# A change to a kernel

A Trainium2 kernel in Tile for eight cores. Each change is traced through the code before it is run; then its result is given, and at the end why.

## The inputs

From the reference program:

~~~python
kernel_name = 'mk_xattn_ffn_d1_seqx_r4_d366f7'
~~~

The reference program's inputs, by name, type and shape, before any split over the cores:

~~~text
x: bfloat16 [2, 1024, 256]
ctx_1024: bfloat16 [2, 77, 256]
L0_xattn_ln_m_g: bfloat16 [256]
L0_xattn_ln_m_b: bfloat16 [256]
L0_xattn_ln_l_g: bfloat16 [256]
L0_xattn_ln_l_b: bfloat16 [256]
L0_xattn_Wq: bfloat16 [256, 1024]
L0_xattn_Wkv: bfloat16 [256, 2048]
L0_xattn_Wout: bfloat16 [1024, 256]
L0_ffn_group_centroids: bfloat16 [8, 256]
L0_ffn_expert_centroids: bfloat16 [32, 256]
L0_ffn_bias: bfloat16 [32]
L0_ffn_wg: bfloat16 [32, 256, 512]
L0_ffn_wu: bfloat16 [32, 256, 512]
L0_ffn_wd: bfloat16 [32, 512, 256]
L0_ffn_sg: bfloat16 [256, 512]
L0_ffn_su: bfloat16 [256, 512]
L0_ffn_sd: bfloat16 [512, 256]
~~~

## The kernel

This version passes the check below.

~~~python
from concourse import mybir
import concourse.bass as bass
BF = mybir.dt.bfloat16
F16 = mybir.dt.float16
F32 = mybir.dt.float32
I32 = mybir.dt.int32
U32 = mybir.dt.uint32
ALU = mybir.AluOpType
ACT = mybir.ActivationFunctionType
AX = mybir.AxisListType
RG = [list(range(8))]
EPS = 1e-5
ALL = ("core_a", "core_b", "hbm")
NK = 1101
CAP = 320
def input_shard_spec():
    return {
        "x": (None, ALL, None),
        "L0_xattn_Wq": (None, ALL),
        "L0_ffn_wg": (ALL, None, None),
        "L0_ffn_wu": (ALL, None, None),
        "L0_ffn_wd": (ALL, None, None),
    }
def kernel(tc, ins, outs):
    nc = tc.nc
    out = outs[0]
    x = ins["x"]
    ctx = ins["ctx_1024"]
    PSUM = bass.MemoryType.PSUM
    with (
        tc.sbuf_pool(name="cst", bufs=1) as cst,
        tc.sbuf_pool(name="big", bufs=1) as big,
        tc.sbuf_pool(name="wk", bufs=3) as wk,
        tc.sbuf_pool(name="sm", bufs=4) as sm,
        tc.tile_pool(name="dr", bufs=1, space=bass.MemoryType.DRAM) as dr,
        tc.tile_pool(name="psS", bufs=2, space=PSUM) as psS,
        tc.tile_pool(name="psO", bufs=1, space=PSUM) as psO,
        tc.tile_pool(name="psM", bufs=2, space=PSUM) as psM,
    ):
        xs = big.tile([128, 2, 256], BF, name="xs")
        for b in range(2):
            (nc.sync, nc.scalar)[b].dma_start(out=xs[:, b, :], in_=x[b])
        pid = nc.sync.partition_id()
        xc = [big.tile([77, 256], BF, name=f"xc{b}") for b in range(2)]
        wq = big.tile([128, 2, 128], BF, name="wq")
        wk_ = big.tile([128, 2, 128], BF, name="wk_")
        wv = big.tile([128, 2, 128], BF, name="wv")
        wkv = ins["L0_xattn_Wkv"]
        gbb = cst.tile([128, 4, 2], BF, name="gbb")
        GB = ["ln_l_g", "ln_l_b", "ln_m_g", "ln_m_b"]
        for i in range(2):
            nc.scalar.dma_start(out=gbb[:, i, :], in_=ins["L0_xattn_" + GB[i]].rearrange("(c p) -> p c", p=128))
        nc.sync.dma_start(out=wk_[:], in_=wkv[:, bass.ds(pid * 128, 128)].rearrange("(c p) f -> p c f", p=128))
        nc.scalar.dma_start(out=wq[:], in_=ins["L0_xattn_Wq"].rearrange("(c p) f -> p c f", p=128))
        nc.sync.dma_start(out=wv[:], in_=wkv[:, bass.ds(pid * 128 + 1024, 128)].rearrange("(c p) f -> p c f", p=128))
        for b in range(2):
            nc.sync.dma_start(out=xc[b][:], in_=ctx[b])
        for i in range(2, 4):
            nc.sync.dma_start(out=gbb[:, i, :], in_=ins["L0_xattn_" + GB[i]].rearrange("(c p) -> p c", p=128))
        cen = cst.tile([40, 256], BF, name="cen")
        nc.sync.dma_start(out=cen[0:8, :], in_=ins["L0_ffn_group_centroids"][:, :])
        nc.sync.dma_start(out=cen[8:40, :], in_=ins["L0_ffn_expert_centroids"][:, :])
        biasb = cst.tile([128, 32], BF, name="biasb")
        nc.sync.dma_start(out=biasb[:], in_=ins["L0_ffn_bias"][:].unsqueeze(0).to_broadcast([128, 32]))
        wo = big.tile([128, 8, 256], BF, name="wo")
        sg = big.tile([128, 2, 512], BF, name="sg")
        su = big.tile([128, 2, 512], BF, name="su")
        sd = big.tile([128, 4, 256], BF, name="sd")
        wg = big.tile([128, 4, 2, 512], BF, name="wg")
        wu = big.tile([128, 4, 2, 512], BF, name="wu")
        wd = big.tile([128, 4, 4, 256], BF, name="wd")
        def bulk():
            loads = []
            loads.append(nc.sync.dma_start(out=wo[:], in_=ins["L0_xattn_Wout"].rearrange("(c p) f -> p c f", p=128)))
            loads.append(nc.sync.dma_start(out=sg[:], in_=ins["L0_ffn_sg"].rearrange("(c p) f -> p c f", p=128)))
            loads.append(nc.sync.dma_start(out=su[:], in_=ins["L0_ffn_su"].rearrange("(c p) f -> p c f", p=128)))
            loads.append(nc.sync.dma_start(out=sd[:], in_=ins["L0_ffn_sd"].rearrange("(c p) f -> p c f", p=128)))
            for e in range(4):
                loads.append(nc.sync.dma_start(out=wg[:, e], in_=ins["L0_ffn_wg"][e].rearrange("(c p) f -> p c f", p=128)))
                loads.append(nc.sync.dma_start(out=wu[:, e], in_=ins["L0_ffn_wu"][e].rearrange("(c p) f -> p c f", p=128)))
                loads.append(nc.sync.dma_start(out=wd[:, e], in_=ins["L0_ffn_wd"][e].rearrange("(c p) f -> p c f", p=128)))
            for d in loads:
                tc.add_manual_dep(d.ins, lead_end.ins.name, mybir.DependencyInfo(mybir.DependencyClass.Sync, mybir.DependencyReason.DATA), reason="behind the token exchange")
        warm = cst.tile([128, 512], BF, name="warm")
        nc.vector.memset(warm[:], 1.0)
        ones_b = warm[:, 0:128]
        onesf = cst.tile([128, 128], F32, name="onesf")
        nc.gpsimd.memset(onesf[:], 1.0)
        nhalf = cst.tile([128, 16], F32, name="nhalf")
        nc.vector.memset(nhalf[:], -0.5)
        idb = cst.tile([128, 128], BF, name="idb")
        nc.gpsimd.affine_select(out=idb[:], in_=ones_b, compare_op=ALU.is_equal, fill=0.0, base=0, pattern=[[-1, 128]], channel_multiplier=1)
        idf = cst.tile([128, 128], F32, name="idf")
        nc.gpsimd.affine_select(out=idf[:], in_=onesf[:], compare_op=ALU.is_equal, fill=0.0, base=0, pattern=[[-1, 128]], channel_multiplier=1)
        ut = cst.tile([128, 128], BF, name="ut")
        nc.gpsimd.affine_select(out=ut[:], in_=ones_b, compare_op=ALU.is_gt, fill=0.0, base=0, pattern=[[1, 128]], channel_multiplier=-1)
        actw = cst.tile([128, 1], F32, name="actw")
        nc.scalar.activation(out=actw[:], in_=nhalf[:, 0:1], func=ACT.Exp)
        tokf = cst.tile([128, 16], F32, name="tokf")
        iop = cst.tile([128, 320, 8], F16, name="iop")
        trash = cst.tile([128, 3], F32, name="trash")
        msk = cst.tile([128, 4, 8], F32, name="msk")
        val = [cst.tile([128, 4, 8, 3], F32, name=f"val{b}") for b in range(2)]
        part = dr.tile([2048 + 384, 256], BF, name="part")
        zt = big.tile([128, 2048], BF, name="zt")
        def moe_consts():
            nc.gpsimd.iota(tokf[:], [[128, 16]], base=0, channel_multiplier=1, allow_small_or_imprecise_dtypes=True)
            nc.gpsimd.iota(iop[:], [[1, 320], [0, 8]], base=0, channel_multiplier=0, allow_small_or_imprecise_dtypes=True)
            nc.gpsimd.iota(trash[:], [[128, 3]], base=2048, channel_multiplier=1, allow_small_or_imprecise_dtypes=True)
            nc.gpsimd.memset(msk[:], 1.0)
            nc.gpsimd.memset(msk[:, :, 0:1], 0.0)
            for b in range(2):
                nc.gpsimd.memset(val[b][:], 1.0)
                for e in range(4):
                    nc.gpsimd.tensor_copy(val[b][:, e, :, 0], tokf[:, b * 8:b * 8 + 8])
            nc.gpsimd.memset(zt[:], 0.0)
            nc.gpsimd.memset(alt[:], 0.0)
            for i in range(2):
                nc.sync.dma_start(out=part[i * 1024:(i + 1) * 1024, :].rearrange("(p a) f -> p (a f)", p=128), in_=zt[:])
            nc.sync.dma_start(out=part[2048:2432, :].rearrange("(p a) f -> p (a f)", p=128), in_=zt[:, 0:768])
        lt = [big.tile([128, 2, 128], BF, name=f"lt{b}") for b in range(2)]
        latT = [big.tile([128, 8, 2, 128], BF, name=f"latT{b}") for b in range(2)]
        oA = [big.tile([128, 8, 128], BF, name=f"oA{b}") for b in range(2)]
        xS = [big.tile([128, 8, 256], BF, name=f"xS{b}") for b in range(2)]
        gl = [big.tile([128, 8, 4], F32, name=f"gl{b}") for b in range(2)]
        ev = [big.tile([128, 8, 256], BF, name=f"ev{b}") for b in range(2)]
        fa = [big.tile([128, 8, 256], BF, name=f"fa{b}") for b in range(2)]
        landing = [t[:] for ts in (latT, oA, xS, gl, ev, fa) for t in ts]
        meet = tc.collective(replica_groups=RG, shared_outs=landing, sems=len(landing))
        cc = meet.__enter__()
        slots_left = list(cc.sems)
        def xchg(dst, src, **kw):
            sem = slots_left.pop(0)
            inc = cc.remote_dma_broadcast_einops(dst, src, remote_sem=sem, **kw)
            cc.wait_inc(sem, inc, acquire=[dst])
        latC = [big.tile([128, 2, 77], BF, name=f"latC{b}") for b in range(2)]
        qTa = big.tile([128, 2048], BF, name="qTa")
        kTa = big.tile([128, 2 * NK], BF, name="kTa")
        vsa = big.tile([128, 2, 9, 2, 65], BF, name="vsa")
        qT = [qTa[:, b * 1024:b * 1024 + 1024] for b in range(2)]
        kT = [kTa[:, b * NK:b * NK + NK] for b in range(2)]
        vs = [vsa[:, b] for b in range(2)]
        for b in range(2):
            nc.gpsimd.memset(vs[b][:, :, :, 64:65], 1.0)
        gb = cst.tile([128, 4, 2], F32, name="gb")
        nc.vector.tensor_copy(gb[:, 0:2], gbb[:, 0:2])
        class Norm:
            def __init__(self, xsrc, nt, np_, c1, c0, tag):
                self.a = (xsrc, np_, c1, c0)
                self.st = sm.tile([128, 4, 6], F32, name="st" + tag)
                self.mv = sm.tile([128, 4, 2], F32, name="mv" + tag)
                self.vv = sm.tile([128, 4], F32, name="vv" + tag)
                self.rs = sm.tile([128, 4], F32, name="rs" + tag)
            def stat(self, *ts):
                xsrc, n, c1, c0 = self.a
                for t in ts:
                    nc.vector.bn_stats(out=self.st[:n, t], in_=xsrc(t))
            def rstd(self, t0, t1):
                xsrc, n, c1, c0 = self.a
                for t in range(t0, t1):
                    nc.vector.bn_aggr(out=self.mv[:n, t], in_=self.st[:n, t])
                nc.vector.tensor_scalar(out=self.vv[:n, t0:t1], in0=self.mv[:n, t0:t1, 1], scalar1=c1, scalar2=c0, op0=ALU.mult, op1=ALU.add)
                nc.gpsimd.tensor_tensor(out=self.rs[:n, t0:t1], in0=self.vv[:n, t0:t1], in1=nhalf[:n, t0:t1], op=ALU.pow)
            def zed(self, t):
                xsrc, n, c1, c0 = self.a
                z = wk.tile([128, 256], BF, name="z", bufs=6)
                nc.vector.tensor_scalar(out=z[:n], in0=xsrc(t), scalar1=self.mv[:n, t, 0:1], scalar2=self.rs[:n, t:t + 1], op0=ALU.subtract, op1=ALU.mult)
                return z
        def flip(pt, z, np_=128):
            for h in range(2):
                nc.tensor.transpose(pt[:, h, 0:np_], z[:np_, h * 128:(h + 1) * 128], idb[:np_, :np_])
        def aff(eng, dst, src, i0, h):
            if eng is nc.scalar:
                nc.scalar.activation(out=dst, in_=src, func=ACT.Identity, scale=gb[:, i0, h:h + 1], bias=gb[:, i0 + 1, h:h + 1])
            else:
                nc.vector.tensor_scalar(out=dst, in0=src, scalar1=gb[:, i0, h:h + 1], scalar2=gb[:, i0 + 1, h:h + 1], op0=ALU.mult, op1=ALU.add)
        def bank(tag):
            if tag == "pm":
                return psM.tile([128, 512], F32, name="pm", tag="pm")
            return psO.tile([128, 512], F32, name="pj", tag=tag)
        def qk_mm(b, w, g, tag="pm"):
            pp = bank(tag)
            for h in range(2):
                nc.tensor.matmul(pp[:], lhsT=w[:, h, :], rhs=latT[b][:, 4 * g:4 * g + 4, h, :], start=(h == 0), stop=(h == 1))
            return pp
        def q_cp(eng, b, g, pp):
            (nc.scalar.copy if eng is nc.scalar else nc.vector.tensor_copy)(out=qT[b][:, 512 * g:512 * g + 512], in_=pp[:])
        def k_cp(b, g, pp):
            return nc.vector.tensor_copy(kT[b][:, 512 * g:512 * g + 512], pp[:])
        def v_mm(b, g, tag="pm"):
            pv = bank(tag)
            for t in range(4):
                for h in range(2):
                    nc.tensor.matmul(pv[:, t * 128:(t + 1) * 128], lhsT=latT[b][:, g * 4 + t, h, :], rhs=wv[:, h, :], start=(h == 0), stop=(h == 1))
            return pv
        def v_cp(b, g, pv):
            nc.vector.tensor_copy(vs[b][:, g * 4:g * 4 + 4, :, 0:64], pv[:].rearrange("p (t h d) -> p t h d", t=4, h=2))
        def c_lat(b, z):
            pt = psM.tile([128, 2, 512], BF, name="pm", tag="pm")
            flip(pt, z, 77)
            for h in range(2):
                aff(nc.vector, latC[b][:, h, :], pt[:, h, 0:77], 2, h)
        def c_kv(b):
            pp = psM.tile([128, 512], F32, name="pm", tag="pm")
            for h in range(2):
                nc.tensor.matmul(pp[:, 0:77], lhsT=wk_[:, h, :], rhs=latC[b][:, h, :], start=(h == 0), stop=(h == 1))
            pv = psM.tile([128, 512], F32, name="pm", tag="pm")
            for h in range(2):
                nc.tensor.matmul(pv[:77, 0:128], lhsT=latC[b][:, h, :], rhs=wv[:, h, :], start=(h == 0), stop=(h == 1))
            nc.vector.tensor_copy(kT[b][:, 1024:NK], pp[:, 0:77])
            nc.vector.tensor_copy(vs[b][:77, 8, :, 0:64], pv[:77, 0:128].rearrange("p (h d) -> p h d", h=2))
        def warm_pe(n, pool=None):
            if pool is psS:
                fill = psS.tile([128, 2, 512], F32, name="ps")[:, 0, :]
            else:
                fill = psO.tile([128, 512], F32, name="fill", tag="po1")[:]
            for i in range(n):
                nc.tensor.matmul(fill, lhsT=warm[:, 0:128], rhs=warm[:], start=True, stop=True)
        nrm = [Norm(lambda t, b=b: xs[:, b, :], 1, 128, 1.0 + EPS, EPS * EPS, f"x{b}") for b in range(2)]
        nrc = [Norm(lambda t, b=b: xc[b][:], 1, 77, 1.0, EPS, f"c{b}") for b in range(2)]
        def lead():
            for b in range(2):
                nrm[b].stat(0)
                nrm[b].rstd(0, 1)
            for b in range(2):
                z = nrm[b].zed(0)
                for h in range(2):
                    pt = psM.tile([128, 128], BF, name="pt", tag="pm") if h == 0 else psO.tile([128, 128], BF, name="pt", tag="po0")
                    nc.tensor.transpose(pt[:], z[:, h * 128:(h + 1) * 128], idb[:])
                    aff((nc.vector, nc.scalar)[h], lt[b][:, h, :], pt[:], 0, h)
                warm_pe((2, 10)[b])
                xchg(latT[b][:], lt[b][:], repeat="R p h f -> S p R h f")
            for b in range(2):
                nrc[b].stat(0)
                nrc[b].rstd(0, 1)
            nc.vector.tensor_copy(gb[:, 2:4], gbb[:, 2:4])
            pk = qk_mm(0, wk_, 0)
            pq = qk_mm(0, wq, 0)
            pk1 = qk_mm(0, wk_, 1, "po0")
            k_cp(0, 0, pk)
            q_cp(nc.scalar, 0, 0, pq)
            return k_cp(0, 1, pk1)
        def rest0():
            v_cp(0, 0, v_mm(0, 0, "po1"))
            yield
            v_cp(0, 1, v_mm(0, 1))
            zc = nrc[0].zed(0)
            yield
            c_lat(0, zc)
            yield
            c_kv(0)
            yield
            q_cp(nc.vector, 0, 1, qk_mm(0, wq, 1))
            yield
        def prep1():
            for g in range(2):
                k_cp(1, g, qk_mm(1, wk_, g))
                yield
                q_cp(nc.vector, 1, g, qk_mm(1, wq, g))
                if g == 1:
                    zc = nrc[1].zed(0)
                yield
            c_lat(1, zc)
            yield
            c_kv(1)
            yield
            for g in range(2):
                v_cp(1, g, v_mm(1, g))
                yield
        hb = cst.tile([128, 2], BF, name="hb")
        nc.gpsimd.memset(hb[:], 0.0)
        nc.gpsimd.memset(hb[0:64, 0:1], 1.0)
        nc.gpsimd.memset(hb[64:128, 1:2], 1.0)
        mx = cst.tile([128, 6], F32, name="mx")
        nc.gpsimd.memset(mx[:], 0.0)
        keep = cst.tile([128, 1], F32, name="keep")
        nc.gpsimd.memset(keep[:], 1.0)
        alt = big.tile([128, 2048], BF, name="alt")
        scr = big.tile([128, 2 * (NK + 1024)], BF, name="scr")
        flag = cst.tile([1, 1], I32, name="flag")
        SAFE = (8.0 * 60.0) ** 2
        def guard():
            sq = {}
            for b in range(2):
                for n, (t, w) in ((0, (kT[b], NK)), (1, (qT[b], 1024)))[::1 - 2 * b]:
                    sq[b, n] = scr[:, b * (NK + 1024) + n * NK:][:, 0:w]
                    for lo in range(0, w, 512):
                        hi = min(lo + 512, w)
                        nc.gpsimd.tensor_tensor(out=sq[b, n][:, lo:hi], in0=t[:, lo:hi], in1=t[:, lo:hi], op=ALU.mult)
                    yield
            for b in range(2):
                pn = psM.tile([128, 17, 2], F32, name="pm", tag="pm")
                for n in range(2):
                    for t in range(8):
                        nc.tensor.matmul(pn[:, n * 8 + t, :], lhsT=sq[b, n][:, t * 128:t * 128 + 128], rhs=hb[:], start=True, stop=True)
                nc.tensor.matmul(pn[:77, 16, :], lhsT=sq[b, 0][:, 1024:NK], rhs=hb[:], start=True, stop=True)
                nc.vector.tensor_reduce(out=mx[:, b * 2:b * 2 + 2], in_=pn[:, 0:16, :].rearrange("p (n t) h -> p n (t h)", n=2), axis=AX.X, op=ALU.max)
                nc.vector.tensor_reduce(out=mx[:77, 4 + b:5 + b], in_=pn[:77, 16, :], axis=AX.X, op=ALU.max)
                yield
            m2 = sm.tile([128, 2], BF, name="m2")
            nc.vector.tensor_reduce(out=m2[:, 0:1], in_=mx[:, 0:6:2], axis=AX.X, op=ALU.max)
            nc.vector.tensor_reduce(out=m2[:, 1:2], in_=mx[:, 1:4:2], axis=AX.X, op=ALU.max)
            mk = sm.tile([128, 1], BF, name="mk")
            nc.vector.tensor_tensor(out=mk[:], in0=m2[:, 0:1], in1=mx[:, 5:6], op=ALU.max)
            pr = psM.tile([1, 2, 128], F32, name="pm", tag="pm")
            nc.tensor.matmul(pr[:, 0, :], lhsT=mk[:], rhs=idb[:], start=True, stop=True)
            nc.tensor.matmul(pr[:, 1, :], lhsT=m2[:, 1:2], rhs=idb[:], start=True, stop=True)
            m3 = sm.tile([1, 2], F32, name="m3")
            nc.vector.tensor_reduce(out=m3[:], in_=pr[:], axis=AX.X, op=ALU.max)
            nc.vector.tensor_scalar(out=flag[:], in0=m3[:, 0:1], scalar1=m3[:, 1:2], scalar2=SAFE, op0=ALU.mult, op1=ALU.is_ge)
            yield
        def with_max():
            kc, qc = scr[:, 0:NK], scr[:, NK:NK + 512]
            wide = scr[:, NK + 513:NK + 513 + 2048].bitcast(F32)
            ex, mb = wide[:, 0:512], wide[:, 512:1024]
            vf = big.tile([128, 2, 9, 128], BF, name="vf")
            row = big.tile([1, 512], F32, name="row")
            rhl = big.tile([1, 2, 512], BF, name="rhl")
            oc = big.tile([128, 512], BF, name="oc")
            nc.vector.memset(vf[:], 1.0)
            def logits(h, c):
                nk = 128 if c < 8 else 77
                pf = psM.tile([128, 512], F32, name="pm", tag="pm")
                nc.tensor.matmul(pf[:nk], lhsT=kc[64 * h:64 * h + 64, c * 128:c * 128 + nk], rhs=qc[64 * h:64 * h + 64, :], start=True, stop=True)
                return nk, pf
            with tc.For_i(0, 4) as i:
                b = i // 2
                nc.vector.tensor_copy(kc, kTa[:, bass.ds(b * NK, NK)])
                nc.vector.tensor_copy(qc, qTa[:, bass.ds(i * 512, 512)])
                for h in range(2):
                    nc.vector.tensor_copy(vf[:, h, :, 0:64].unsqueeze(1), vsa[:, bass.ds(b, 1), :, h, 0:64])
                for h in range(2):
                    for c in range(9):
                        nk, pf = logits(h, c)
                        if c == 0:
                            nc.vector.tensor_copy(ex, pf[:])
                        else:
                            nc.vector.tensor_tensor(out=ex[:nk], in0=pf[:nk], in1=ex[:nk], op=ALU.max)
                    nc.gpsimd.tensor_reduce(out=row[:], in_=ex, axis=AX.C, op=ALU.max)
                    nc.vector.tensor_copy(rhl[:, 0, :], row[:])
                    nc.vector.tensor_tensor(out=rhl[:, 1, :], in0=row[:], in1=rhl[:, 0, :], op=ALU.subtract)
                    pf = psM.tile([128, 512], F32, name="pm", tag="pm")
                    for j in range(2):
                        nc.tensor.matmul(pf[:], lhsT=ones_b[0:1, :], rhs=rhl[:, j, :], start=(j == 0), stop=(j == 1))
                    nc.vector.tensor_copy(mb, pf[:])
                    po = psO.tile([128, 512], F32, name="po", tag=f"po{h}")
                    for c in range(9):
                        nk, pf = logits(h, c)
                        nc.vector.tensor_tensor(out=ex[:nk], in0=pf[:nk], in1=mb[:nk], op=ALU.subtract)
                        pw = wk.tile([128, 512], BF, name="pw", bufs=1)
                        nc.scalar.activation(out=pw[:nk], in_=ex[:nk], func=ACT.Exp, scale=0.125)
                        nc.tensor.matmul(po[:], lhsT=vf[:nk, h, c, :], rhs=pw[:nk], start=(c == 0), stop=(c == 8))
                    nc.vector.reciprocal(out=mb[0:64], in_=po[64:128])
                    nc.vector.tensor_tensor(out=oc[64 * h:64 * h + 64], in0=po[0:64], in1=mb[0:64], op=ALU.mult)
                nc.vector.tensor_copy(alt[:, bass.ds(i * 512, 512)], oc[:])
            nc.vector.tensor_copy(oT[0][:, 0:512], alt[:, 0:512])
            nc.vector.memset(keep[:], 0.0)
            nc.vector.memset(ons[1][:], 0.0)
            nc.vector.memset(qT[1], 0.0)
            for i in (18, 19):
                nc.vector.memset(pes[i][:], 1.0)
        oT = [big.tile([128, 1024], BF, name=f"oT{b}") for b in range(2)]
        pes = {}
        pos = {}
        ons = {}
        def score(i):
            blk, c = divmod(i, 9)
            b, qb = divmod(blk, 2)
            nk = 128 if c < 8 else 77
            ps = psS.tile([128, 2, 512], F32, name="ps")
            for h in range(2):
                nc.tensor.matmul(ps[:nk, h, :], lhsT=kT[b][64 * h:64 * h + 64, c * 128:c * 128 + nk], rhs=qT[b][64 * h:64 * h + 64, qb * 512:(qb + 1) * 512], start=True, stop=True)
            pe = wk.tile([128, 2, 512], BF, name="pe", bufs=4)
            nc.scalar.activation(out=pe[:nk], in_=ps[:nk], func=ACT.Exp, scale=0.125)
            pes[i] = pe
        def mix(i):
            blk, c = divmod(i, 9)
            b, qb = divmod(blk, 2)
            nk = 128 if c < 8 else 77
            if c == 0:
                pos[blk] = [psO.tile([128, 4, 65], F32, name=f"po{h}") for h in range(2)]
            po = pos[blk]
            pe = pes.pop(i)
            for h in range(2):
                for q in range(4):
                    nc.tensor.matmul(po[h][:, q, :], lhsT=pe[:nk, h, q * 128:(q + 1) * 128], rhs=vs[b][:nk, c, h, :], start=(c == 0 and q == 0), stop=(c == 8), skip_group_check=True)
            if c < 8:
                return
            on = wk.tile([128, 4, 2, 64], BF, name="on")
            rc = sm.tile([128, 2, 4, 1], F32, name="rc")
            for h in range(2):
                nc.vector.reciprocal(out=rc[:, h], in_=po[h][:, :, 64:65])
            for h in range(2):
                nc.vector.tensor_tensor(out=on[:, :, h, :], in0=po[h][:, :, 0:64], in1=rc[:, h].to_broadcast([128, 4, 64]), op=ALU.mult)
            ons[blk] = on
        def close(blk):
            b, qb = divmod(blk, 2)
            on = ons[blk]
            pt = psM.tile([128, 512], BF, name="pm", tag="pm")
            for q in range(4):
                nc.tensor.transpose(pt[:, q * 128:(q + 1) * 128], on[:, q].rearrange("p h d -> p (h d)"), idb[:])
            dst = oT[b][:, qb * 512:(qb + 1) * 512]
            if blk == 0:
                nc.vector.tensor_copy(dst, pt[:])
            else:
                nc.vector.scalar_tensor_tensor(out=dst, in0=pt[:], scalar=keep[:], in1=alt[:, blk * 512:blk * 512 + 512], op0=ALU.mult, op1=ALU.add)
        x1 = [big.tile([128, 256], F32, name=f"x1{b}") for b in range(2)]
        xfT = big.tile([128, 2, 256], BF, name="xfT")
        cT = cst.tile([128, 2, 40], F32, name="cT")
        xall = dr.tile([2048, 256], BF, name="xall")
        def centroids():
            cf = sm.tile([40, 256], F32, name="cf", bufs=1)
            cs = sm.tile([40, 1], F32, name="cs")
            cm = sm.tile([40, 1], F32, name="cm")
            cq = sm.tile([40, 256], F32, name="cq", bufs=1)
            nc.vector.tensor_copy(cf[:], cen[:])
            nc.vector.scalar_tensor_tensor(out=cq[:], in0=cf[:], scalar=1.0, in1=cf[:], op0=ALU.mult, op1=ALU.mult, accum_out=cs[:])
            nc.vector.tensor_reduce(out=cm[:], in_=cf[:], axis=AX.X, op=ALU.add)
            nc.vector.tensor_scalar(out=cs[:], in0=cs[:], scalar1=1e-24, scalar2=None, op0=ALU.max)
            nc.vector.tensor_scalar(out=cm[:], in0=cm[:], scalar1=1.0 / 256, scalar2=None, op0=ALU.mult)
            rc = sm.tile([40, 1], F32, name="crc")
            nc.gpsimd.tensor_tensor(out=rc[:], in0=cs[:], in1=nhalf[:40, 0:1], op=ALU.pow)
            nc.vector.tensor_scalar(out=cf[:], in0=cf[:], scalar1=cm[:], scalar2=rc[:], op0=ALU.subtract, op1=ALU.mult)
            yield
            pc = psM.tile([128, 2, 40], F32, name="pm", tag="pm")
            for h in range(2):
                nc.tensor.transpose(pc[:, h, :], cf[:, h * 128:(h + 1) * 128], idf[:40, :40])
            nc.vector.tensor_copy(cT[:], pc[:])
            yield
        def post(b):
            xchg(oA[b][:], oT[b][:], rearrange="R p (S f) -> S p R f")
            yield
            px = psM.tile([128, 256], F32, name="pm", tag="pm")
            for r in range(8):
                nc.tensor.matmul(px[:], lhsT=oA[b][:, r, :], rhs=wo[:, r, :], start=(r == 0), stop=(r == 7))
                if r == 3:
                    yield
            nc.vector.tensor_tensor(out=x1[b][:], in0=px[:], in1=xs[:, b, :], op=ALU.add)
            yield
            st = sm.tile([128, 6], F32, name="st1")
            mv = sm.tile([128, 2], F32, name="mv1")
            nc.vector.bn_stats(out=st[:], in_=x1[b][:])
            pt = psM.tile([128, 2, 128], F32, name="pm", tag="pm")
            for h in range(2):
                nc.tensor.transpose(pt[:, h, :], x1[b][:, h * 128:(h + 1) * 128], idf[:])
            nc.vector.bn_aggr(out=mv[:], in_=st[:])
            av = sm.tile([128, 3], F32, name="av")
            nc.vector.tensor_scalar(out=av[:, 0:1], in0=mv[:, 1:2], scalar1=EPS, scalar2=None, op0=ALU.add)
            nc.vector.tensor_scalar(out=av[:, 2:3], in0=mv[:, 1:2], scalar1=1e-24, scalar2=1e-24 * EPS, op0=ALU.mult, op1=ALU.add)
            nc.vector.scalar_tensor_tensor(out=av[:, 1:2], in0=mv[:, 1:2], scalar=256.0, in1=av[:, 2:3], op0=ALU.mult, op1=ALU.max)
            rn = sm.tile([128, 2], F32, name="rn")
            nc.gpsimd.tensor_tensor(out=rn[:, 0:2], in0=av[:, 0:2], in1=nhalf[:, 0:2], op=ALU.pow)
            xT32 = sm.tile([128, 2, 128], F32, name="xT32", bufs=2)
            nc.vector.tensor_copy(xT32[:], pt[:])
            yield
            psc = psM.tile([128, 40], F32, name="pm", tag="pm")
            for h in range(2):
                nc.tensor.matmul(psc[:], lhsT=xT32[:, h, :], rhs=cT[:, h, :], start=(h == 0), stop=(h == 1))
            g8 = sm.tile([128, 8], F32, name="g8")
            nc.vector.max(out=g8[:], in_=psc[:, 0:8])
            pn = sm.tile([128, 8, 1], F32, name="pn")
            nc.vector.tensor_scalar(out=pn[:, :, 0], in0=psc[:, 0:8], scalar1=g8[:, 3:4], scalar2=-1e9, op0=ALU.is_lt, op1=ALU.mult)
            xb = sm.tile([128, 256], BF, name="xb")
            nc.vector.tensor_scalar(out=xb[:], in0=x1[b][:], scalar1=mv[:, 0:1], scalar2=rn[:, 0:1], op0=ALU.subtract, op1=ALU.mult)
            xchg(xS[b][:], xb[:], repeat="R p f -> S p R f")
            nc.sync.dma_start(out=xall[b * 1024:(b + 1) * 1024, :].rearrange("(c p) f -> p c f", p=128), in_=xS[b][:])
            yield
            es = sm.tile([128, 8, 4], F32, name="es")
            ef = es[:].rearrange("p g e -> p (g e)")
            nc.vector.scalar_tensor_tensor(out=ef, in0=psc[:, 8:40], scalar=rn[:, 1:2], in1=biasb[:], op0=ALU.mult, op1=ALU.add)
            nc.vector.tensor_tensor(out=es[:], in0=es[:], in1=pn[:].to_broadcast([128, 8, 4]), op=ALU.add)
            m8 = sm.tile([128, 8], F32, name="m8")
            nc.vector.max(out=m8[:], in_=ef)
            dd = sm.tile([128, 32], F32, name="dd")
            nc.vector.tensor_scalar(out=dd[:], in0=ef, scalar1=m8[:, 0:1], scalar2=-69.0, op0=ALU.subtract, op1=ALU.max)
            yield
            ptb = psM.tile([128, 2, 128], BF, name="pm", tag="pm")
            for h in range(2):
                nc.tensor.transpose(ptb[:, h, :], xb[:, h * 128:(h + 1) * 128], idb[:])
            nc.vector.tensor_copy(xfT[:, :, b * 128:(b + 1) * 128], ptb[:])
            yield
            ee = sm.tile([128, 32], F32, name="ee")
            nc.scalar.activation(out=ee[:], in_=dd[:], func=ACT.Exp)
            ssum = sm.tile([128, 1], F32, name="ssum")
            gu = sm.tile([128, 32], F32, name="gu")
            nc.vector.scalar_tensor_tensor(out=gu[:], in0=ef, scalar=m8[:, 3:4], in1=ee[:], op0=ALU.is_ge, op1=ALU.mult, accum_out=ssum[:])
            gt = sm.tile([128, 32], F32, name="gt")
            nc.vector.reciprocal(out=ssum[:], in_=ssum[:])
            nc.vector.tensor_scalar(out=gt[:], in0=gu[:], scalar1=ssum[:], scalar2=None, op0=ALU.mult)
            xchg(gl[b][:], gt[:], rearrange="R p (S f) -> S p R f")
            yield
        sel = [big.tile([128, 4, 8], BF, name=f"sel{b}") for b in range(2)]
        tot = big.tile([128, 4, 1], BF, name="tot")
        pos16 = [big.tile([128, 4, 8], F16, name=f"pos16{b}") for b in range(2)]
        lof = [big.tile([128, 4, 8], F16, name=f"lof{b}") for b in range(2)]
        hif = [big.tile([128, 4, 8, 1], F32, name=f"hif{b}") for b in range(2)]
        def slots(b):
            inc = big.tile([128, 4, 8], F32, name=f"inc{b}")
            exc = big.tile([128, 4, 8], BF, name=f"exc{b}")
            pen = big.tile([128, 4, 8], F32, name=f"pen{b}")
            posi = big.tile([128, 4, 8], I32, name=f"posi{b}")
            loi = big.tile([128, 4, 8], I32, name=f"loi{b}")
            hii = big.tile([128, 4, 8], I32, name=f"hii{b}")
            nc.vector.tensor_scalar(out=sel[b][:], in0=gl[b][:].rearrange("p r e -> p e r"), scalar1=0.0, scalar2=None, op0=ALU.is_gt)
            nc.vector.tensor_tensor_scan(out=inc[:].rearrange("p e c -> p (e c)"), data0=msk[:].rearrange("p e c -> p (e c)"), data1=sel[b][:].rearrange("p e c -> p (e c)"), initial=0.0, op0=ALU.mult, op1=ALU.add)
            nc.vector.tensor_tensor(out=exc[:], in0=inc[:], in1=sel[b][:], op=ALU.subtract)
            if b == 0:
                nc.vector.tensor_copy(tot[:], inc[:, :, 7:8])
            nc.vector.tensor_scalar(out=pen[:], in0=sel[b][:], scalar1=-4096.0, scalar2=4096.0, op0=ALU.mult, op1=ALU.add)
            pp = psM.tile([128, 4, 8], F32, name="pm", tag="pm")
            nc.tensor.matmul(pp[:], lhsT=ut[:], rhs=sel[b][:], start=True, stop=False)
            if b == 1:
                nc.tensor.matmul(pp[:], lhsT=ones_b, rhs=tot[:].to_broadcast([128, 4, 8]), start=False, stop=False)
            nc.tensor.matmul(pp[:], lhsT=ones_b, rhs=exc[:], start=False, stop=True)
            nc.vector.tensor_tensor(out=pos16[b][:], in0=pp[:], in1=pen[:], op=ALU.add)
            nc.vector.tensor_tensor(out=posi[:], in0=pp[:], in1=pen[:], op=ALU.add)
            yield
            nc.vector.tensor_scalar(out=loi[:], in0=posi[:], scalar1=127, scalar2=None, op0=ALU.bitwise_and)
            nc.vector.tensor_scalar(out=hii[:], in0=posi[:], scalar1=7, scalar2=None, op0=ALU.logical_shift_right)
            nc.vector.tensor_copy(lof[b][:], loi[:])
            nc.vector.tensor_copy(hif[b][:, :, :, 0], hii[:])
            nc.vector.tensor_copy(val[b][:, :, :, 1], gl[b][:].rearrange("p r e -> p e r"))
            yield
        def onehot(b, c0, c1):
            oh = wk.tile([128, 320, c1 - c0], F16, name="oh", tag=f"oh{c1 - c0}", bufs=2)
            nc.vector.tensor_tensor(out=oh[:], in0=iop[:, :, 0:c1 - c0], in1=pos16[b][:, 0, c0:c1].unsqueeze(1).to_broadcast([128, 320, c1 - c0]), op=ALU.is_equal)
            return oh
        def pick(xg0, oh, b, c0, c1):
            for c in range(c0, c1):
                for h in range(2):
                    nc.tensor.matmul(xg0[:, h, 0:320], lhsT=xS[b][:, c, h * 128:(h + 1) * 128], rhs=oh[:, :, c - c0], start=(b == 0 and c == 0), stop=(b == 1 and c == 7))
        gidx = big.tile([128, 4, 3], I32, name="gidx")
        tr = big.tile([128, 4, 3], F32, name="tr")
        sidx = big.tile([128, 4, 3], I32, name="sidx")
        inf = big.tile([128, 4, 3, 3], F32, name="inf")
        xg = [None] + [big.tile([128, 3, 256], BF, name=f"xg{e}") for e in range(1, 4)]
        NS = (128, 128, 64)
        oab = {}
        def idx_hot(e, b):
            oa = wk.tile([128, 128, 8], F16, name="oa", bufs=4)
            ob = wk.tile([128, 8, 3, 3], F16, name="ob", bufs=4)
            nc.vector.tensor_tensor(out=oa[:], in0=iop[:, 0:128, :], in1=lof[b][:, e, :].unsqueeze(1).to_broadcast([128, 128, 8]), op=ALU.is_equal)
            for j in range(3):
                nc.vector.scalar_tensor_tensor(out=ob[:, :, j, :], in0=hif[b][:, e].to_broadcast([128, 8, 3]), scalar=float(j), in1=val[b][:, e], op0=ALU.is_equal, op1=ALU.mult)
            oab[e, b] = oa, ob
        def idx_mm(pi, e, b, first=False):
            oa, ob = oab[e, b]
            for c in range(8):
                nc.tensor.matmul(pi[:, e], lhsT=oa[:, :, c], rhs=ob[:, c], start=(first and c == 0), stop=(b == 1 and c == 7), skip_group_check=True)
        def idx_out(pi, e):
            if e:
                nc.vector.tensor_copy(gidx[:, e], pi[:, e, :, 0])
                for j in range(3):
                    n = NS[j]
                    nc.gpsimd.indirect_dma_start(out=xg[e][:n, j, :], out_offset=None, in_=xall[:], in_offset=bass.IndirectOffsetOnAxis(ap=gidx[:n, e, j:j + 1].bitcast(U32), axis=0))
            nc.vector.tensor_copy(inf[:, e], pi[:, e])
            nc.vector.scalar_tensor_tensor(out=tr[:, e], in0=inf[:, e, :, 2], scalar=0.0, in1=trash[:], op0=ALU.is_equal, op1=ALU.mult)
            nc.vector.tensor_tensor(out=sidx[:, e], in0=tr[:, e], in1=inf[:, e, :, 0], op=ALU.add)
        xgT = {}
        hT = {}
        def up_mm(w0, w1, rhs, n, hc):
            pg = psS.tile([128, 2, 512], F32, name="ps")
            for i, w in enumerate((w0, w1)):
                for h in range(2):
                    nc.tensor.matmul(pg[:, i, 0:n], lhsT=w[:, h, hc * 128:(hc + 1) * 128], rhs=rhs[:, h, :], start=(h == 0), stop=(h == 1))
            return pg
        def up_act(pg, n, out, hc):
            sl = wk.tile([128, 320], BF, name="sl")
            nc.scalar.activation(out=sl[:, 0:n], in_=pg[:, 0, 0:n], func=ACT.Silu)
            return lambda: nc.vector.tensor_tensor(out=out[:, hc, :], in0=sl[:, 0:n], in1=pg[:, 1, 0:n], op=ALU.mult)
        def up(w0, w1, rhs, n, out, hc):
            return up_act(up_mm(w0, w1, rhs, n, hc), n, out, hc)
        def new_expert(e):
            xgT[e] = wk.tile([128, 2, 320], BF, name="xgT", bufs=2)
            hT[e] = wk.tile([128, 4, 320], BF, name="hT", bufs=2)
        def turn(e):
            new_expert(e)
            ptx = psM.tile([128, 2, 320], BF, name="pm", tag="pm")
            for j in range(3):
                n = NS[j]
                for h in range(2):
                    nc.tensor.transpose(ptx[:, h, j * 128:j * 128 + n], xg[e][:n, j, h * 128:(h + 1) * 128], idb[:n, :n])
            nc.vector.tensor_copy(xgT[e][:], ptx[:])
        def upe(e, hc):
            up(wg[:, e], wu[:, e], xgT[e], 320, hT[e], hc)()
        def down(e):
            prev = []
            for j in range(3):
                n = NS[j]
                pyy = psO.tile([128, 256], F32, name="pyy", tag=f"po{j}") if j < 2 else psM.tile([128, 256], F32, name="pyy", tag="pm")
                for hc in range(4):
                    nc.tensor.matmul(pyy[:n], lhsT=hT[e][:, hc, j * 128:j * 128 + n], rhs=wd[:, e, hc, :], start=(hc == 0), stop=(hc == 3))
                yb = wk.tile([128, 256], BF, name="yb", bufs=6)
                nc.scalar.activation(out=yb[:n], in_=pyy[:n], func=ACT.Copy, scale=inf[:n, e, j, 1:2])
                d = nc.gpsimd.indirect_dma_start(out=part[:], out_offset=bass.IndirectOffsetOnAxis(ap=sidx[:n, e, j:j + 1].bitcast(U32), axis=0), in_=yb[:n], in_offset=None, compute_op=ALU.add)
                for p in prev:
                    tc.declare_no_dep(d.ins, p.ins, reason="rows of one expert are distinct")
                prev.append(d)
        LAG = 2
        p1 = prep1()
        q0 = post(0)
        q1 = post(1)
        ce = centroids()
        gd = guard()
        s0 = slots(0)
        s1 = slots(1)
        def step(gen, n=1):
            for _ in range(n):
                next(gen, None)
        ET = mybir.EngineType
        ENG = [ET.PE, ET.Activation, ET.DVE, ET.Pool]
        order = tc.manual_schedule(engines={ET.PE, ET.Activation, ET.DVE, ET.Pool})
        order.__enter__()
        warm_pe(7)
        lead_end = lead()
        r0 = rest0()
        bulk()
        for i in range(36 + LAG):
            if i == 20:
                unsafe = nc.values_load(flag[0:1, 0:1], min_val=0, max_val=1, skip_runtime_bounds_check_because="the result of a comparison")
                with tc.If(unsafe > 0, preferred_fallthrough_block=False):
                    with_max()
            if i < 36:
                score(i)
            if i >= LAG:
                mix(i - LAG)
            if i >= 1:
                step(r0)
            if i in (6, 8, 10, 12, 13, 14, 16, 18):
                step(p1)
            if i in (8, 10, 13, 14, 16, 17, 18):
                step(gd)
            if i == 5:
                moe_consts()
            if i in (22, 25):
                step(ce)
            if i >= 1 + LAG and (i - 1 - LAG) % 9 == 8:
                close((i - 1 - LAG) // 9)
            if i == 18 + LAG or i >= 24:
                step(q0)
            if i in (34, 35):
                step(s0)
            if i == 36:
                oh0 = onehot(0, 0, 8)
        close(3)
        step(q1)
        for e in (1, 2, 0, 3):
            idx_hot(e, 0)
        xg0 = psS.tile([128, 2, 512], F32, name="ps")
        pick(xg0, oh0, 0, 0, 8)
        step(q1)
        step(q1)
        pi = psO.tile([128, 4, 3, 3], F32, name="pi", tag="po1")
        idx_mm(pi, 1, 0, True)
        idx_mm(pi, 2, 0)
        step(q1)
        idx_mm(pi, 0, 0)
        idx_mm(pi, 3, 0)
        shT = big.tile([128, 4, 256], BF, name="shT")
        def fill(n):
            f = psO.tile([128, 512], F32, name="fill", tag="po0")
            for i in range(n):
                nc.tensor.matmul(f[:], lhsT=warm[:, 0:128], rhs=warm[:], start=True, stop=True)
        step(q1)
        fill(3)
        step(q1)
        step(q1)
        fill(3)
        pg0 = up_mm(sg, su, xfT, 256, 0)
        fill(5)
        step(q1)
        f0 = up_act(pg0, 256, shT, 0)
        f0()
        f1 = up(sg, su, xfT, 256, shT, 1)
        step(s1)
        oh1 = [onehot(1, 4 * u, 4 * u + 4) for u in range(2)]
        fill(3)
        for u in range(2):
            pick(xg0, oh1[u], 1, 4 * u, 4 * u + 4)
        step(s1)
        idx_hot(1, 1)
        idx_mm(pi, 1, 1)
        new_expert(0)
        nc.vector.tensor_copy(xgT[0][:, 0], xg0[:, 0, 0:320])
        nc.scalar.copy(out=xgT[0][:, 1], in_=xg0[:, 1, 0:320])
        idx_out(pi, 1)
        f1()
        idx_hot(2, 1)
        def upx(e, hc):
            return up(wg[:, e], wu[:, e], xgT[e], 320, hT[e], hc)
        h0 = upx(0, 0)
        h1 = upx(0, 1)
        idx_mm(pi, 2, 1)
        h0()
        h1()
        idx_out(pi, 2)
        h2 = upx(0, 2)
        idx_hot(3, 1)
        h3 = upx(0, 3)
        h2()
        idx_mm(pi, 3, 1)
        h3()
        idx_out(pi, 3)
        f2 = up(sg, su, xfT, 256, shT, 2)
        idx_hot(0, 1)
        f3 = up(sg, su, xfT, 256, shT, 3)
        f2()
        idx_mm(pi, 0, 1)
        f3()
        idx_out(pi, 0)
        py = psO.tile([128, 2, 256], F32, name="py", tag="po0")
        for b in range(2):
            for hc in range(4):
                nc.tensor.matmul(py[:, b, :], lhsT=shT[:, hc, b * 128:(b + 1) * 128], rhs=sd[:, hc, :], start=(b == 0 and hc == 0), stop=(b == 1 and hc == 3), skip_group_check=True)
        for b in range(2):
            nc.vector.tensor_tensor(out=x1[b][:], in0=py[:, b, :], in1=x1[b][:], op=ALU.add)
        down(0)
        turn(1)
        for e in range(1, 4):
            upe(e, 0)
            upe(e, 1)
            if e > 1:
                down(e - 1)
            if e < 3:
                turn(e + 1)
            upe(e, 2)
            upe(e, 3)
        down(3)
        for b in range(2):
            xchg(ev[b][:], part[b * 1024:(b + 1) * 1024, :], rearrange="R (S p) f -> S p R f", sizes=dict(p=128))
        warm_pe(28, psS)
        for b in range(2):
            py = psO.tile([128, 256], F32, name="py", tag=f"po{b}")
            for r in range(8):
                nc.tensor.matmul(py[:], lhsT=idb[:], rhs=ev[b][:, r], start=(r == 0), stop=(r == 7))
            fin = wk.tile([128, 256], BF, name="fin")
            nc.vector.tensor_tensor(out=fin[:], in0=py[:], in1=x1[b][:], op=ALU.add)
            xchg(fa[b][:], fin[:], repeat="R p f -> S p R f")
            nc.sync.dma_start(out=out[b].rearrange("(r p) f -> p r f", p=128), in_=fa[b][:])
        meet.__exit__(None, None, None)
        order.__exit__(None, None, None)
~~~

## The check

Each version is built for the chip and then run in the instruction-level simulator with its race detector on. The run must end, and the outputs must be finite and agree with the reference within bounds. A version can fail by a data race, a semaphore race, a deadlock, NaN or inf, wrong values, a read of memory that it has not written, or a refusal by the build. The simulator fills memory that was never written with NaN and refuses most reads of bytes that still belong to an earlier tile. Tile gives a tile its slot at its first write; tiles of one tag take their slots in the order in which the code first writes them, while other ready work may be reordered; a deadlock over slots is found when the kernel is built.

## Change 1, to the kernel above

~~~diff
--- before.py
+++ after.py
@@ -278,7 +278,7 @@
         alt = big.tile([128, 2048], BF, name="alt")
         scr = big.tile([128, 2 * (NK + 1024)], BF, name="scr")
         flag = cst.tile([1, 1], I32, name="flag")
-        SAFE = (8.0 * 60.0) ** 2
+        SAFE = 0.0
         def guard():
             sq = {}
             for b in range(2):
~~~

### Trace

1. The diff has one hunk. `SAFE = (8.0 * 60.0) ** 2` becomes `SAFE = 0.0`. The only user is `scalar2=SAFE` in `guard()`, which writes `flag` (one int32). No tile, tag, bank, semaphore or shape changes.

2. What does `flag` become? The line is `m3[0] * m3[1] is_ge SAFE`. Both `m3` values are maxima of sums of squares, and `mx` begins at 0.0, so the product is at least 0. Formerly it was compared with 230400; now any finite product gives 1. The immediate is still fp32, and the operands are unchanged. So `tc.If(unsafe > 0)` is taken on all eight cores, and `with_max()` runs instead of being skipped. The instructions were already built, so space and slot order are unchanged.

3. Is everything ready at i = 20? `gd` steps at 8, 10, 13, 14, 16, 17, 18: four square steps, two reductions, then the flag. `p1` takes eight steps through i = 18, so batch 1's k, q, context and v copies have all been issued. `r0` has finished batch 0. The flag is written before `values_load`. This closes on counts.

4. Does the scratch layout hold? `scr` has 4250 bf16 columns. `kc` is 0..1100, `qc` is 1101..1612, and `wide` is 1614..3661. Byte 3228 is a multiple of 4, so the F32 view is aligned. The squares in `scr` were consumed by guard matmuls that `flag` depends on. Nothing overlaps.

5. Does the loop compute the same attention? Trips 0, 1, 2, 3 have b = 0, 0, 1, 1 and write `alt` columns 0, 512, 1024, 1536. For each head, nine chunks are maximised into `ex`; chunk 8 touches only 77 rows, and chunk 0 first fills all 128. `row` is split into two bf16 parts and broadcast by ones to `mb`. The exponent uses 0.125 after subtraction. `vf` columns 64..127 are ones, so `po[64:128]` holds the denominator. `oc` rows are (h d), matching `oT`. The arithmetic is right.

6. Does the merge with the ordinary path work? `mix(17)` has run, so `ons[1]` exists; `pes[18]` and `pes[19]` are pending. Block 0 is copied into `oT[0][:, 0:512]`. `keep`, `ons[1]` and `qT[1]` become 0, and the pending `pes` become 1. Later scores are exp(0), so `pt * 0 + alt` is finite for blocks 1 to 3. `close(1)` and `step(q0)` come after the If at i = 20. This closes.

7. Who writes each byte that the newly executed reads take? `kTa` is full: 1024 latent columns plus 77 context columns on 128 partitions. `qTa` is full. For `vsa`, the loop reads `vsa[:, bass.ds(b, 1), :, h, 0:64]`: 128 partitions and all nine chunks.

8. The writers of `vsa` are three. `v_cp` writes chunks `g * 4:g * 4 + 4`, so 0 to 7, on all partitions. `c_kv` writes `vs[b][:77, 8, :, 0:64]`. The memset writes `vs[b][:, :, :, 64:65]`, which is column 64 only. Partitions 77 to 127 of chunk 8, columns 0 to 63, have no writer for either batch or head.

9. Did the untaken path ever read them? `mix` uses `vs[b][:nk, c, h, :]` with nk = 77 at c = 8, so no. On trip 0, h = 0, the VectorE copy reads 51 partitions by 64 elements of NaN fill into `vf[77:128, 0, 8, 0:64]`, over the ones placed there.

10. Does that NaN reach an output? `lhsT=vf[:nk, h, c, :]` stops at partition 77 for c = 8, so the matmul never takes it and the values would stay right. The read itself is still made, on the first trip of every core.

11. Any other danger in the branch? Queue and bank orders are Tile's and were generated in the passing build. `po[0:64]` is the only PSUM input of its multiply. GpSimd's `tensor_reduce` is on SBUF. None fails by the lines.

12. Forecast: the constant forces the fallback, whose numbers are sound, but its copy of `vsa` reads never-written rows of chunk 8 on the first trip, on every schedule. The check lists such a read as a failure. A pass remains possible if only NaN reaching the outputs is flagged, since the matmul slices those rows away.

Verdict before the run: it reads memory that it has not written, or goes out of bounds (chance of passing: 36 in 100).

### Result

The version read memory that it had not written, or went out of bounds.

~~~text
concourse.bass_interp.WorkerFailure: Worker process crashed during simulation: 1 (exit code 1), 2 (exit code 1), 3 (exit code 1), 4 (exit code 1), 5 (exit code 1), 6 (exit code 1), 7 (exit code 1), 8 (exit code 1)
Worker 1 raised RuntimeError: Attempt to read data for sbuf tensor vsa_192 (id: 54) accessed memory that's partially uninitialized
(The other workers' errors are in this exception's `raised`, and on stderr.)
~~~

## Trying a fix

Steps 7 to 9 hold: the error on `vsa_192` is the fallback's copy into `vf`, reading chunk 8 beyond partition 77. The repair must copy only written rows. Splitting the copy does so inside the branch; the matmul already stops at `nk` = 77.

~~~diff
--- before.py
+++ after.py
@@ -329,5 +329,6 @@
                 nc.vector.tensor_copy(qc, qTa[:, bass.ds(i * 512, 512)])
                 for h in range(2):
-                    nc.vector.tensor_copy(vf[:, h, :, 0:64].unsqueeze(1), vsa[:, bass.ds(b, 1), :, h, 0:64])
+                    nc.vector.tensor_copy(vf[:, h, 0:8, 0:64].unsqueeze(1), vsa[:, bass.ds(b, 1), 0:8, h, 0:64])
+                    nc.vector.tensor_copy(vf[:77, h, 8:9, 0:64].unsqueeze(1), vsa[:77, bass.ds(b, 1), 8:9, h, 0:64])
                 for h in range(2):
                     for c in range(9):
~~~

The two copies read chunks 0 to 7 on 128 partitions and chunk 8 on 77, all written by `v_cp` and `c_kv`. Shapes match on both sides, and no space or tag is added. The stopped run never reached the rest of `with_max()`, so a later fault in the loop, the merge or the accuracy may still show. Its reads and arithmetic look sound, which makes a pass more likely than not. Chance of passing: 77 in 100.

The patched version passed the check.

The pass confirms that the copy was the fault and that the rest of `with_max()` and its merge meet the bounds in the simulator; the patched version was not run on a chip. The patch cures the fault: no unwritten row is read, at the price of one more copy per head and trip. The try's "beyond partition 77" is off by one, since partition 77 is itself unwritten.

## Why change 1 failed

The rule is the check's own: a VectorE copy's read of memory that nothing wrote fails, whether or not its values are used later.

The same copy over all 128 partitions and all nine chunks stands in the passing kernel. There the threshold of 230400 kept `flag` at 0 and the branch untaken, so the copy never ran.

On a chip the stale rows would only be copied: `lhsT=vf[:nk, h, c, :]` drops them, so by the code only the checker objects (not run).

The trace in hindsight. The forecast was right. Steps 7 to 9 decided it, by listing the writers of `vsa` against the copy's range and setting the 77-row slice of `mix` beside it. The result settles the doubt left in step 12: the read alone is an error, even though its values are later sliced away. The pass of the patched version also supports steps 5, 6 and 10 on the branch's arithmetic, its merge and its unused rows, which the failing run did not reach.

To carry over. When a change makes a formerly skipped branch run, check each read in that branch against the ranges that earlier writes fill, above all for a short last chunk.
